# A change to a kernel

A Trainium2 kernel in Tile. Each change is traced through the code before it is run; then its result is given, and at the end why.

## The reference

~~~python
import numpy as np
import jax
import jax.numpy as jnp
def _softmax(x, axis=-1):
    return jax.nn.softmax(x, axis=axis)
def _gelu(x):
    return jax.nn.gelu(x, approximate=True)
def _silu(x):
    return jax.nn.silu(x)
def _sigmoid(x):
    return jax.nn.sigmoid(x)
def _layernorm(x, axis=-1, eps=1e-05):
    m = jnp.mean(x, axis=axis, keepdims=True)
    v = jnp.var(x, axis=axis, keepdims=True)
    return (x - m) / jnp.sqrt(v + eps)
def _scatter_add(tgt, idx, src, axis=0):
    return tgt.at[idx].add(src)
def _segment_sum(src, seg, n):
    return jax.ops.segment_sum(src, seg, n)
kernel_name = 'mk_adaln_d1_jaxref_r8_9aa6c8'
def setup_inputs(seed: int=0):
    np.random.seed(seed)
    _w = jnp.asarray
    def _L0_attn_setup():
        import jax, jax.numpy as jnp
        from jax import lax
        import numpy as np
        D_MODEL = 256
        D_INNER = 256
        D_STATE = 64
        NH = 32
        HEADDIM = D_INNER // NH
        D_CONV = 4
        CONV_DIM = D_INNER + 2 * NH * D_STATE
        IN_DIM = 2 * D_INNER + 2 * NH * D_STATE + NH
        B_SZ, L_SEQ = (2, 128)
        def segsum(a):
            T = a.shape[-1]
            strict = jnp.tril(jnp.ones((T, T), bool), -1)
            X = jnp.where(strict, a[..., :, None], 0.0)
            S = jnp.cumsum(X, axis=-2)
            keep = jnp.tril(jnp.ones((T, T), bool))
            return jnp.where(keep, S, -jnp.inf)
        key = jax.random.key(seed)
        ks = jax.random.split(key, 5)
        s = 0.02
        return {'u': jax.random.normal(ks[0], (B_SZ, L_SEQ, D_MODEL), jnp.float32), 'W_in': jax.random.normal(ks[1], (IN_DIM, D_MODEL), jnp.float32) * s, 'conv_w': jax.random.normal(ks[2], (CONV_DIM, 1, D_CONV), jnp.float32) * 0.2, 'conv_b': jnp.zeros((CONV_DIM,), jnp.float32), 'z_bias': jnp.zeros((D_INNER,), jnp.float32), 'D': jnp.ones((NH,), jnp.float32), 'W_out': jax.random.normal(ks[3], (D_MODEL, D_INNER), jnp.float32) * s}
    _L0_attn_in = _L0_attn_setup()
    def _L0_ffn_setup():
        import jax, jax.numpy as jnp
        import numpy as np
        B, S, D, H = (4, 256, 256, 1024)
        def fwht(x):
            orig_shape = x.shape
            n = orig_shape[-1]
            x = x.reshape(-1, n)
            h = 1
            while h < n:
                xb = x.reshape(-1, n // (2 * h), 2, h)
                a = xb[:, :, 0, :]
                b = xb[:, :, 1, :]
                x = jnp.stack([a + b, a - b], axis=2).reshape(-1, n)
                h *= 2
            scale = jnp.asarray(1.0 / np.sqrt(n), dtype=x.dtype)
            return (x * scale).reshape(orig_shape)
        key = jax.random.key(seed)
        kx, k1, k2, k3 = jax.random.split(key, 4)
        x = jax.random.normal(kx, (B, S, D), dtype=jnp.float32)
        W1 = jax.random.normal(k1, (H, D), dtype=jnp.float32) * (1.0 / np.sqrt(D))
        W2 = jax.random.normal(k2, (D, H), dtype=jnp.float32) * (1.0 / np.sqrt(H))
        W3 = jax.random.normal(k3, (H, D), dtype=jnp.float32) * (1.0 / np.sqrt(D))
        return {'x': x, 'W1': W1, 'W2': W2, 'W3': W3}
    _L0_ffn_in = _L0_ffn_setup()
    _L0_c = _w((lambda *s: np.random.randn(*s).astype(np.float32) * 0.05)(4, 256))
    _L0_wmod = _w((lambda *s: np.random.randn(*s).astype(np.float32) * 0.05)(256, 6 * 256) * 256 ** (-0.5))
    _d = {'L0_attn_u': _L0_attn_in['u'], 'L0_attn_W_in': _L0_attn_in['W_in'], 'L0_attn_conv_w': _L0_attn_in['conv_w'], 'L0_attn_conv_b': _L0_attn_in['conv_b'], 'L0_attn_z_bias': _L0_attn_in['z_bias'], 'L0_attn_D': _L0_attn_in['D'], 'L0_attn_W_out': _L0_attn_in['W_out'], 'L0_ffn_W1': _L0_ffn_in['W1'], 'L0_ffn_W2': _L0_ffn_in['W2'], 'L0_ffn_W3': _L0_ffn_in['W3'], 'L0_c': _L0_c, 'L0_wmod': _L0_wmod}
    _x0 = _d['L0_attn_u']
    _d['L0_attn_u'] = jax.random.normal(jax.random.fold_in(jax.random.key(seed), 1), (4, 512, 256), dtype=_x0.dtype)
    del _x0
    return _d
def reference(L0_attn_u, L0_attn_W_in, L0_attn_conv_w, L0_attn_conv_b, L0_attn_z_bias, L0_attn_D, L0_attn_W_out, L0_ffn_W1, L0_ffn_W2, L0_ffn_W3, L0_c, L0_wmod):
    def _L0_attn_ref(u, W_in, conv_w, conv_b, z_bias, D, W_out):
        import jax, jax.numpy as jnp
        from jax import lax
        import numpy as np
        D_MODEL = 256
        D_INNER = 256
        D_STATE = 64
        NH = 32
        HEADDIM = D_INNER // NH
        D_CONV = 4
        CONV_DIM = D_INNER + 2 * NH * D_STATE
        IN_DIM = 2 * D_INNER + 2 * NH * D_STATE + NH
        B_SZ, L_SEQ = (2, 128)
        def segsum(a):
            T = a.shape[-1]
            strict = jnp.tril(jnp.ones((T, T), bool), -1)
            X = jnp.where(strict, a[..., :, None], 0.0)
            S = jnp.cumsum(X, axis=-2)
            keep = jnp.tril(jnp.ones((T, T), bool))
            return jnp.where(keep, S, -jnp.inf)
        b, l, _ = u.shape
        proj = u @ W_in.T
        xBC, z, A_log = jnp.split(proj, [CONV_DIM, CONV_DIM + D_INNER], axis=-1)
        xc = lax.conv_general_dilated(xBC.transpose(0, 2, 1), conv_w, (1,), [(D_CONV - 1, 0)], feature_group_count=CONV_DIM)
        xBC = (xc + conv_b[None, :, None]).transpose(0, 2, 1)
        x, Bm, Cm = jnp.split(xBC, [D_INNER, D_INNER + NH * D_STATE], axis=-1)
        x = x.reshape(b, l, NH, HEADDIM)
        Bm = Bm.reshape(b, l, NH, D_STATE)
        Cm = Cm.reshape(b, l, NH, D_STATE)
        a = -jax.nn.softplus(A_log).transpose(0, 2, 1)
        Lm = jnp.exp(segsum(a))
        M = jnp.einsum('blhn,bshn,bhls->bhls', Cm, Bm, Lm)
        y = jnp.einsum('bhls,bshp->blhp', M, x)
        y = y + D[None, None, :, None] * x
        y = y.reshape(b, l, D_INNER)
        out = y * jax.nn.silu(z + z_bias) @ W_out.T
        return out
    def _L0_ffn_ref(x, W1, W2, W3):
        import jax, jax.numpy as jnp
        import numpy as np
        B, S, D, H = (4, 256, 256, 1024)
        def fwht(x):
            orig_shape = x.shape
            n = orig_shape[-1]
            x = x.reshape(-1, n)
            h = 1
            while h < n:
                xb = x.reshape(-1, n // (2 * h), 2, h)
                a = xb[:, :, 0, :]
                b = xb[:, :, 1, :]
                x = jnp.stack([a + b, a - b], axis=2).reshape(-1, n)
                h *= 2
            scale = jnp.asarray(1.0 / np.sqrt(n), dtype=x.dtype)
            return (x * scale).reshape(orig_shape)
        up_gate = jnp.einsum('bsd,hd->bsh', x, W1)
        up_lin = jnp.einsum('bsd,hd->bsh', x, W3)
        hidden = jax.nn.silu(up_gate) * up_lin
        hidden = fwht(hidden)
        out = jnp.einsum('bsh,dh->bsd', hidden, W2)
        return out
    x = L0_attn_u
    mod = (_silu(L0_c) @ L0_wmod).reshape(L0_c.shape[0], 6, 1, -1)
    sa, ca, ga, sb, cb, gb = (mod[:, 0], mod[:, 1], mod[:, 2], mod[:, 3], mod[:, 4], mod[:, 5])
    ga = (2 * (ga >= 0) - 1) * jnp.maximum(jnp.abs(ga), 0.25)
    gb = (2 * (gb >= 0) - 1) * jnp.maximum(jnp.abs(gb), 0.25)
    h = _layernorm(x, axis=-1) * (1 + ca) + sa
    x = x + ga * _L0_attn_ref(h, L0_attn_W_in, L0_attn_conv_w, L0_attn_conv_b, L0_attn_z_bias, L0_attn_D, L0_attn_W_out)
    h = _layernorm(x, axis=-1) * (1 + cb) + sb
    x = x + gb * _L0_ffn_ref(h, L0_ffn_W1, L0_ffn_W2, L0_ffn_W3)
    return x
_drawn_inputs = setup_inputs
def setup_inputs(seed=0):
    import zlib
    import numpy as np
    out = dict(_drawn_inputs(seed))
    spreads = {'L0_attn_conv_b': (0.0, 0.1), 'L0_attn_z_bias': (0.0, 0.1), 'L0_attn_D': (1.0, 0.2)}
    factors = {}
    for name, (base, spread) in spreads.items():
        noise = np.random.default_rng([zlib.crc32(name.encode()), seed]).standard_normal(out[name].shape)
        drawn = base * np.exp(spread * noise) if base else spread * noise
        out[name] = jnp.asarray(drawn.astype(out[name].dtype))
    for name, factor in factors.items():
        out[name] = (out[name] * factor).astype(out[name].dtype)
    return out
~~~

## The kernel

This version passes the check below.

~~~python
from contextlib import ExitStack
import ml_dtypes
import numpy as np
import concourse.bacc as bacc
import concourse.bass as bass
import concourse.tile as tile
from concourse import mybir
from concourse.bass_utils import run_bass_kernel_spmd
F32 = mybir.dt.float32
F32R = mybir.dt.float32r
BF16 = mybir.dt.bfloat16
AF = mybir.ActivationFunctionType
ALU = mybir.AluOpType
PSUM = bass.MemoryType.PSUM
DRAM = bass.MemoryType.DRAM
NB, S, DM = 4, 512, 256
NH, HD = 32, 8
Q = 64
NC = S // Q
HF = 1024
EPS = 1e-5
BF = ml_dtypes.bfloat16
def mamba_ffn(tc, ctx, u, c_t, wmod, win_t, cw, cb, zb, dsk, wo_t, w13_t, w2_t,
              k_ident, k_reset, k_dl, k_dr, k_had, out):
    nc = tc.nc
    ve, ac, gp, pe = nc.vector, nc.scalar, nc.gpsimd, nc.tensor
    E = ctx.enter_context
    NL = 6
    E(tc.manual_schedule(engines={mybir.EngineType.SP}))
    const = E(tc.tile_pool(name="const", bufs=1))
    wk = E(tc.tile_pool(name="wk", bufs=2))
    dram = E(tc.tile_pool(name="dram", bufs=1, space=DRAM))
    ps_p = E(tc.tile_pool(name="ps_p", bufs=3, space=PSUM))
    ps_m = E(tc.tile_pool(name="ps_m", bufs=3, space=PSUM))
    ps_1 = E(tc.tile_pool(name="ps_1", bufs=1, space=PSUM))
    later, now = {}, [0]
    def after(steps, fn, *args):
        later.setdefault(now[0] + steps, []).append(lambda: fn(*args))
    def tick(k):
        now[0] = k
        for fn in later.pop(k, []):
            fn()
    def cload(src, shape, name, eng=nc.scalar):
        t = const.tile(shape, F32, name=name)
        eng.dma_start(t, src)
        return t
    def work(shape, name, tag, bufs=2, dtype=F32):
        return wk.tile(shape, dtype, name=name, tag=tag, bufs=bufs)
    def mtile(shape, name):
        return ps_m.tile(shape, F32, name=name, tag="m")
    def ptile(name):
        return ps_p.tile([128, S], F32, name=name, tag="p")
    def load_x(which, b, src):
        t = work([128, 4, DM], f"x{which}{b}", "x", 1)
        nc.sync.dma_start(t, src)
        return t
    def tok_rows(ap):
        return ap.rearrange("(t p) d -> p t d", p=128)
    x_in = {0: load_x(0, 0, tok_rows(u[0]))}
    c_sb = cload(c_t.rearrange("(k p) b -> p k b", p=128), [128, 2, NB], "c_sb")
    ident = cload(k_ident, [128, 128], "ident")
    msc = const.tile([128, 8, NB], F32, name="msc")
    gdr = dram.tile([NB, 2, DM], F32, name="gdr")
    th = const.tile([128, 2, NB], F32, name="th")
    ac.activation(th, c_sb, AF.Tanh, scale=0.5)
    sc = const.tile([128, 2, NB], F32, name="sc")
    ve.scalar_tensor_tensor(sc, th, 1.0, c_sb, ALU.add, ALU.mult)
    ve.tensor_scalar(sc, sc, 0.5, None, ALU.mult)
    def load_mod(grp, eng, *tag):
        t = wms[grp] = work([128, 2, DM], f"wm{grp}", *tag)
        eng.dma_start(t, wmod[:, DM * grp : DM * grp + DM].rearrange("(k p) c -> p k c", p=128))
        return t
    wms = {}
    for grp in (0, 1):
        load_mod(grp, nc.scalar, "bt", 6)
    def modulation(which):
        pm = mtile([128, 4, NB], f"pm{which}")
        for w in range(2):
            wm = wms[3 * which + w]
            for k in range(2):
                for kk in range(2):
                    pe.matmul(pm[:, 2 * w + k], wm[:, kk, 128 * k : 128 * k + 128], sc[:, kk],
                              start=(kk == 0), stop=(kk == 1))
        ve.tensor_copy(msc[:, 4 * which : 4 * which + 2], pm[:, 0:2])
        ve.tensor_scalar(msc[:, 4 * which + 2 : 4 * which + 4], pm[:, 2:4], 1.0, None, ALU.add)
    def gates():
        pg = mtile([128, 512], "pg")
        for n, grp in enumerate((2, 5)):
            wm = wms[grp]
            for kk in range(2):
                pe.matmul(pg[:NB, 256 * n : 256 * n + 256], sc[:, kk], wm[:, kk],
                          start=(kk == 0), stop=(kk == 1))
        gr = work([NB, 512], "gr", "l", NL)
        sg = work([NB, 512], "sg", "l", NL)
        ve.tensor_scalar(sg, pg[:NB], 0.0, 2.0, ALU.is_ge, ALU.mult)
        ac.activation(gr, pg[:NB], AF.Abs)
        ve.tensor_scalar(gr, gr, 0.25, None, ALU.max)
        ve.scalar_tensor_tensor(gr, sg, -1.0, gr, ALU.add, ALU.mult)
        after(2, nc.sync.dma_start, gdr, gr.rearrange("b (n d) -> b n d", n=2))
    modulation(0)
    def load_gate(which, b):
        t = work([128, DM], f"gate{which}{b}", "gate")
        nc.sync.dma_start(t, bass.AP(gdr.tensor, gdr.offset + (2 * b + which) * DM, [[0, 128], [1, DM]]))
        return t
    reset = cload(k_reset, [128, 128], "reset")
    cw_sb = cload(cw, [128, 34, 4], "cw_sb")
    cb_sb = cload(cb, [128, 34], "cb_sb")
    zb_sb = cload(zb, [128, 2], "zb_sb")
    d_sb = cload(dsk, [128, 2], "d_sb")
    hzb = const.tile([128, 2], F32, name="hzb")
    gp.tensor_scalar(hzb, zb_sb, 0.5, None, ALU.mult)
    neghalf = const.tile([128, 4], F32, name="neghalf")
    gp.memset(neghalf, -0.5)
    xpad = const.tile([128, 2, NC, 4, 32], F32, name="xpad")
    sts = [const.tile([128, NC - 1, 4, 32], F32, name=f"sts{pp}") for pp in range(2)]
    xwz = const.tile([128, 4, 4, 2, 2, 16], F32, name="xwz")
    for t in [xpad, xwz] + sts:
        gp.memset(t, 0.0)
    dls = [const.tile([94, 8, 128], BF16, name=f"dl{n}") for n in range(2)]
    drs = [const.tile([94, 4, S], BF16, name=f"dr{n}") for n in range(2)]
    for t in dls:
        nc.scalar.dma_start(t, k_dl.unsqueeze(1).to_broadcast([94, 8, 128]))
    for t in drs:
        nc.scalar.dma_start(t, k_dr.unsqueeze(1).to_broadcast([94, 4, S]))
    def fetch(src, c0, width, name, tag="stage", bufs=3):
        ts = []
        for k in range(2):
            t = work([128, width], f"{name}{k}_{c0}", tag, bufs)
            nc.sync.dma_start(t, src[128 * k : 128 * k + 128, c0 : c0 + width])
            ts.append(t)
        return ts
    def split(dst, c0, width, ts):
        for k, t in enumerate(ts):
            d = dst[:, :, k, c0 : c0 + width]
            ve.tensor_copy(d[:, 0], t)
            gp.tensor_tensor(d[:, 1], t, d[:, 0].bitcast(F32), ALU.subtract)
    wa = const.tile([128, 2, 32], F32, name="wa")
    nc.sync.dma_start(wa, win_t[:, 512:544].rearrange("(k p) c -> p k c", p=128))
    wxz = {}
    wo = const.tile([128, 2, 2, DM], F32R, name="wo")
    wq = {}
    def fetch_quad(n, half, **kw):
        return fetch(win_t[:, 544 + 1024 * n : 544 + 1024 * n + 1024], 512 * half, 512, f"wq{n}", **kw)
    def split_quad(n, half, ts):
        if half == 0:
            wq[n] = work([128, 2, 2, 1024], f"wq{n}", "wq", 2, F32R)
        split(wq[n], 512 * half, 512, ts)
    def load_quad(n, half):
        split_quad(n, half, fetch_quad(n, half))
    def fetch_xz(i, **kw):
        return fetch(win_t[:, 256 * i : 256 * i + 256], 0, 256, f"wxz{i}", **kw)
    def split_xz(i, ts):
        wxz[i] = work([128, 2, 2, 256], f"wxz{i}", "wxz", 1, F32R)
        split(wxz[i], 0, 256, ts)
    def load_wo():
        for k in range(2):
            st = work([128, 512], f"wo{k}", "stage", 3)
            nc.sync.dma_start(st[:, :DM], wo_t[128 * k : 128 * k + 128])
            ve.tensor_scalar(st[:, :DM], st[:, :DM], 0.5, None, ALU.mult)
            ve.tensor_copy(wo[:, 0, k], st[:, :DM])
            gp.tensor_tensor(wo[:, 1, k], st[:, :DM], wo[:, 0, k].bitcast(F32), ALU.subtract)
    w2d = dram.tile([128, 8, 2, DM], F32, name="w2d")
    had = cload(k_had, [128, 128], "had")
    w2s = {}
    def prepare_w2(cc):
        src, dst = [work([128, 8, 64], f"w2{v}{cc}", "stage", 3) for v in "ab"]
        nc.sync.dma_start(src, w2_t[cc])
        for h in (1, 2, 4):
            v = "p (x two h) d -> p two x h d"
            s_, d_ = src.rearrange(v, two=2, h=h), dst.rearrange(v, two=2, h=h)
            ve.tensor_tensor(d_[:, 0], s_[:, 0], s_[:, 1], ALU.add)
            gp.tensor_tensor(d_[:, 1], s_[:, 0], s_[:, 1], ALU.subtract)
            src, dst = dst, src
        w2s[cc] = src
    def finish_w2(cc):
        src = w2s.pop(cc)
        ph = mtile([128, 8, 64], f"hd{cc}")
        pe.matmul(ph, had, src, start=True, stop=True)
        hi, lo = [work([128, 8, 64], f"w2{v}{cc}", "stage", 3, F32R) for v in ("hi", "lo")]
        ac.activation(hi, ph, AF.Copy)
        ve.tensor_tensor(lo, ph, hi.bitcast(F32), ALU.subtract)
        for v, t in enumerate((hi, lo)):
            after(1, nc.sync.dma_start, w2d[:, :, v, 64 * cc : 64 * cc + 64], t.bitcast(F32))
    PASSES = ((0, 0), (0, 1), (1, 0))
    def proj(ps, w, c0, ht):
        n = 0
        for k in range(2):
            for a, b in PASSES:
                pe.matmul(ps, w[:, a, k, c0 : c0 + 128], ht[k][:, b], start=(n == 0), stop=(n == 5))
                n += 1
    def normalize(b, which, x):
        mv = work([128, 4, 2], f"mv{which}{b}", "mv")
        rs = work([128, 4], f"rs{which}{b}", "rs")
        xn = work([128, 4, DM], f"xn{which}{b}", "xn", 1)
        for t in range(4):
            bs = work([128, 6], f"bs{which}{b}{t}", "bs")
            ve.bn_stats(bs, x[:, t])
            ve.bn_aggr(mv[:, t], bs)
        ve.tensor_scalar(rs, mv[:, :, 1], EPS, None, ALU.add)
        gp.tensor_tensor(rs, rs, neghalf, ALU.pow)
        for t in range(4):
            ve.tensor_scalar(xn[:, t], x[:, t], mv[:, t, 0:1], rs[:, t : t + 1], ALU.subtract, ALU.mult)
        return xn
    def modulate(b, which, xn):
        full, hts = [], []
        for k in range(2):
            pt = mtile([128, S], f"pt{which}{b}{k}")
            for t in range(4):
                pe.transpose(pt[:, 128 * t : 128 * t + 128], xn[:, t, 128 * k : 128 * k + 128], ident)
            sh = msc[:, 4 * which + k, b : b + 1]
            scl = msc[:, 4 * which + 2 + k, b : b + 1]
            f = work([128, S], f"hf{which}{b}{k}", "hf")
            ht = work([128, 2, S], f"ht{which}{b}{k}", "ht", 6, F32R)
            ac.activation(ht[:, 0], pt, AF.Identity, bias=sh, scale=scl)
            ve.tensor_scalar(f, pt, scl, sh, ALU.mult, ALU.add)
            ve.tensor_tensor(ht[:, 1], f, ht[:, 0].bitcast(F32), ALU.subtract)
            full.append(f)
            hts.append(ht)
        return full, hts
    def spill(name, tiles):
        d = dram.tile([128, 2, 2, S], F32, name=name)
        for k in range(2):
            after(2, nc.sync.dma_start, d[:, k], tiles[k].bitcast(F32))
        return d
    def refill(name, d):
        ts = []
        for k in range(2):
            t = work([128, 2, S], f"{name}{k}", "ht", 6, F32R)
            gp.dma_start(t, d[:, k])
            ts.append(t)
        return ts
    ht, htd, h2d, x2d, ygd = {}, {}, {}, {}, {}
    wdec, p_dr, p_dr3, p_end = {}, {}, {}, {}
    xns, fulls, phss, dfs = {}, {}, {}, {}
    def prologue(b, part):
        if part == 0:
            if b not in x_in:
                x_in[b] = load_x(0, b, tok_rows(u[b]))
            xns[b] = normalize(b, 0, x_in.pop(b))
        elif part == 1:
            fulls[b], ht[0, b] = modulate(b, 0, xns.pop(b))
            htd[b] = spill(f"htd{b}", ht[0, b])
        elif part == 2:
            full = fulls.pop(b)
            pa = mtile([128, 128], f"pa{b}")
            for k in range(2):
                for t in range(4):
                    pe.matmul(pa[32 * t : 32 * t + 32], wa[:, k], full[k][:, 128 * t : 128 * t + 128],
                              start=(k == 0), stop=(k == 1), skip_group_check=True, tile_position=(0, 32 * t))
            e = work([128, 128], f"spe{b}", "spe", 1)
            at = work([128, 128], f"at{b}", "at", 1)
            ac.activation(e, pa, AF.Abs)
            ve.tensor_scalar(at, pa, 0.0, -1.0, ALU.max, ALU.mult)
            ac.activation(e, e, AF.Exp, scale=-1.0)
            ac.activation(e, e, AF.Ln, bias=1.0)
            ve.tensor_tensor(at, at, e, ALU.subtract)
            phs = phss[b] = work([128, 128], f"phs{b}", "phs", 1)
            ve.tensor_tensor_scan(phs, reset, at, 0.0, ALU.mult, ALU.add)
            parts = work([128, 3, 128], f"parts{b}", "parts", 1, BF16)
            rest = work([128, 128], f"rest{b}", "at", 1)
            ve.tensor_copy(parts[:, 0], phs)
            ve.tensor_tensor(rest, phs, parts[:, 0], ALU.subtract)
            ve.tensor_copy(parts[:, 1], rest)
            ve.tensor_tensor(parts[:, 2], rest, parts[:, 1], ALU.subtract)
            p_dr3[b] = dram.tile([NH, 3, S], BF16, name=f"p3{b}")
            p_dr[b] = dram.tile([NH, S], F32, name=f"pd{b}")
            p_end[b] = dram.tile([NH, NC], F32, name=f"pend{b}")
            for t in range(4):
                nc.sync.dma_start(p_dr3[b][:, :, 128 * t : 128 * t + 128], parts[32 * t : 32 * t + 32])
            after(1, write_sums, b, phs)
        elif part == 3:
            phs = phss.pop(b)
            df = dfs[b] = work([128, 128], f"df{b}", "df", 1)
            p_c = phs.rearrange("p (c l) -> p c l", l=Q)
            ve.tensor_tensor(df.rearrange("p (c l) -> p c l", l=Q), p_c[:, :, Q - 1 :].to_broadcast([128, 2, Q]),
                             p_c, ALU.subtract)
            ac.activation(df, df, AF.Exp)
        else:
            pw = mtile([128, 128], f"pw{b}")
            pe.transpose(pw, dfs.pop(b), ident)
            wdec[b] = const.tile([128, 4, NH], F32, name=f"wd{b}")
            ac.activation(wdec[b].rearrange("p t h -> p (t h)"), pw, AF.Copy)
    def write_sums(b, phs):
        for t in range(4):
            nc.sync.dma_start(p_dr[b][:, 128 * t : 128 * t + 128], phs[32 * t : 32 * t + 32])
            nc.sync.dma_start(p_end[b][:, 2 * t : 2 * t + 2], phs[32 * t : 32 * t + 32, Q - 1 :: Q])
    def conv(ps, tl, dst):
        w = cw_sb[:, tl]
        ac.activation(dst, ps, AF.Identity, bias=cb_sb[:, tl : tl + 1], scale=w[:, 3:4])
        v = work([128, S], "cv", "cv", 3)
        ac.activation(v, ps, AF.Copy, scale=w[:, 0:1])
        ve.scalar_tensor_tensor(dst[:, 1:], ps[:, : S - 1], w[:, 2:3], dst[:, 1:], ALU.mult, ALU.add)
        ve.scalar_tensor_tensor(dst[:, 2:], ps[:, : S - 2], w[:, 1:2], dst[:, 2:], ALU.mult, ALU.add)
        gp.tensor_tensor(dst[:, 3:], dst[:, 3:], v[:, : S - 3], ALU.add)
    units = [(i, b) for i in range(2) for b in range(NB)]
    NP = 64
    def where(k):
        i, b = units[k // 8]
        return i, b, (k // 4) % 2, k % 4
    lts, bcs, ccs, bts, exs, xcs, xds, dcs, stt, pys, zts = {}, {}, {}, {}, {}, {}, {}, {}, {}, {}, {}
    def load_d(m):
        n, pp = divmod(m, 2)
        i, b = units[n]
        t = p_dr3[b]
        if pp == 0:
            for part in range(3):
                src = bass.AP(t.tensor, t.offset + (16 * i * 3 + part) * S, [[Q, NC], [3 * S, 16], [1, Q]])
                nc.sync.dma_start(dls[n % 2][64 + 8 * part : 72 + 8 * part], src)
        src = bass.AP(t.tensor, t.offset + (16 * i + 2 * pp) * 3 * S, [[S, 6], [12 * S, 4], [1, S]])
        nc.sync.dma_start(drs[pp][88:94], src)
    def prep_l(k):
        i, b, pp, g = where(k)
        pl = mtile([128, S], f"pl{k}")
        pe.matmul(pl, dls[k // 8 % 2][:, 2 * g + pp], drs[pp][:, g], start=True, stop=True)
        lts[k] = work([128, S], f"l{k}", "l", NL)
        ac.activation(lts[k], pl, AF.Exp)
    def project(k):
        i, b, pp, g = where(k)
        w = wq[2 * i + pp]
        tl = 2 + 8 * (2 * i + pp) + 2 * g
        for half, (dct, nm, nb) in enumerate(((bcs, "bc", 3), (ccs, "cc", 8))):
            pb = ptile(f"p{nm}{k}")
            proj(pb, w, 256 * g + 128 * half, ht[i, b])
            dct[k] = work([128, S], f"{nm}{k}", nm, nb)
            conv(pb, tl + half, dct[k])
    def attend(k):
        bc, cc, lt = bcs.pop(k), ccs[k], lts[k]
        pg = mtile([128, S], f"pG{k}")
        for c in range(NC):
            for j in range(2):
                r, l = slice(64 * j, 64 * j + 64), slice(Q * c, Q * c + Q)
                pe.matmul(pg[r, l], bc[r, l], cc[r, l], start=True, stop=True)
        ve.tensor_tensor(lt, pg, lt, ALU.mult)
        pt = mtile([128, 4, 128], f"bT{k}")
        for t in range(4):
            pe.transpose(pt[:, t], bc[:, 128 * t : 128 * t + 128], ident)
        bts[k] = work([128, 4, 128], f"bt{k}", "bt", 6)
        ac.activation(bts[k], pt, AF.Copy)
    def x_part1(n):
        i, b = units[n]
        ex = work([128, S], f"ex{n}", "ex")
        nc.sync.dma_start(ex, bass.AP(p_dr[b].tensor, p_dr[b].offset + 16 * i * S, [[S, 16], [0, 8], [1, S]]))
        ac.activation(ex, ex, AF.Exp)
        exs[n] = ex
        de = work([128, 16, NC], f"de{n}", "de", 1)
        for pp in range(2):
            nc.sync.dma_start(de[:, 8 * pp : 8 * pp + 8].rearrange("p (g j) c -> p g (j c)", j=2),
                              bass.AP(p_end[b].tensor, p_end[b].offset + (16 * i + 2 * pp) * NC,
                                      [[0, 128], [4 * NC, 4], [1, 2 * NC]]))
        ac.activation(de, de, AF.Exp)
        ve.memset(de[:, :, 0:1], 0.0)
        dc = dcs[n] = work([128, 16, HD, NC], f"dc{n}", "dc", 1)
        ac.activation(dc, de.unsqueeze(2).to_broadcast([128, 16, HD, NC]), AF.Copy)
        px = ptile(f"px{n}")
        proj(px, wxz[i], 0, ht[i, b])
        xcs[n] = work([128, S], f"xc{n}", "xc")
        conv(px, i, xcs[n])
    def x_part2(n):
        xds[n] = []
        for hf in range(2):
            xd = work([128, 4, 2, Q], f"xd{n}{hf}", "xd", 2)
            xch = xcs[n][:, 256 * hf : 256 * hf + 256].rearrange("p (c l) -> p c l", l=Q)
            ac.activation(xd, xch.unsqueeze(2).to_broadcast([128, 4, 2, Q]), AF.Copy)
            xds[n].append(xd)
    def x_part3(n):
        i, b = units[n]
        for hf, xd in enumerate(xds.pop(n)):
            pt = mtile([128, 4, 128], f"xt{n}{hf}")
            for c in range(4):
                pe.transpose(pt[:, c], xd[:, c].rearrange("p r l -> p (r l)"), ident)
            for pp in range(2):
                for j in range(2):
                    o = 8 * (2 * pp + j)
                    src = pt[64 * j : 64 * j + 64].rearrange("p c (g x) -> p c g x", g=4)[:, :, :, o : o + 8]
                    ve.tensor_copy(xpad[64 * j : 64 * j + 64, pp, 4 * hf : 4 * hf + 4, :, o : o + 8], src)
            for q in range(2):
                sl = slice(64 * q, 64 * q + 64)
                for t in range(2):
                    tt = 2 * hf + t
                    src = pt[sl, 2 * t + q].rearrange("p (a h x) -> p a h x", h=2, x=8)
                    dst = xwz[sl, tt, :, :, q].rearrange("p g a (h x) -> p (g a) h x", x=8)
                    wv = wdec[b][sl, tt, 16 * i : 16 * i + 16].rearrange("p (a h) -> p a h", h=2)
                    ve.tensor_tensor(dst, src, wv.unsqueeze(3).to_broadcast([64, 8, 2, 8]), ALU.mult)
    def states(m):
        pp = m % 2
        pst = mtile([128, 4, 128], f"ps{m}")
        for t in range(4):
            for g in range(4):
                pe.matmul(pst[32 * g : 32 * g + 32, t], xwz[:, t, g, pp].rearrange("p q x -> p (q x)"),
                          bts[4 * m + g][:, t], start=True, stop=True, tile_position=(0, 32 * g))
        for g in range(4):
            bts.pop(4 * m + g)
        stt[m] = work([128, 4, 128], f"st{m}", "st", 1)
        ac.activation(stt[m], pst, AF.Copy)
    def intra(m):
        n, pp = divmod(m, 2)
        if pp == 0:
            pys[n] = (ps_1.tile([128, S], F32, name=f"py{n}", tag="y"),
                      ps_1.tile([128, S], F32, name=f"pi{n}", tag="yi"))
        py = pys[n][0]
        for c in range(NC):
            for g in range(4):
                l = slice(Q * c, Q * c + Q)
                pe.matmul(py[32 * g : 32 * g + 32, l], xpad[:, pp, c, g], lts[4 * m + g][:, l],
                          start=(pp == 0 and c == 0), stop=(pp == 1), skip_group_check=True,
                          tile_position=(0, 32 * g))
        for g in range(4):
            lts.pop(4 * m + g)
    def turn_states(m):
        n, pp = divmod(m, 2)
        st = stt.pop(m)
        pt = mtile([128, 4, 16, NC], f"sT{m}")
        for t in range(4):
            pe.transpose(pt[:, :, :, 2 * t : 2 * t + 2].rearrange("p g x q -> p g q x"), st[:, t], ident)
        sn = work([128, 4, 16, NC], f"sn{m}", "xd", 2)
        ve.tensor_tensor_scan(sn.rearrange("p g x c -> p (g x c)"),
                              dcs[n][:, 8 * pp : 8 * pp + 8].rearrange("p h x c -> p (h x c)"),
                              pt.rearrange("p g x c -> p (g x c)"), 0.0, ALU.mult, ALU.add)
        for j in range(2):
            o, sl = 8 * (2 * pp + j), slice(64 * j, 64 * j + 64)
            ac.activation(sts[pp][sl, :, :, o : o + 8].rearrange("p c g x -> p g x c"),
                          sn[sl, :, 8 * j : 8 * j + 8, : NC - 1], AF.Copy)
    def inter(m):
        n, pp = divmod(m, 2)
        pi = pys[n][1]
        for c in range(1, NC):
            for g in range(4):
                l = slice(Q * c, Q * c + Q)
                pe.matmul(pi[32 * g : 32 * g + 32, l], sts[pp][:, c - 1, g], ccs[4 * m + g][:, l],
                          start=(pp == 0 and c == 1), stop=(pp == 1), skip_group_check=True,
                          tile_position=(0, 32 * g))
        for g in range(4):
            ccs.pop(4 * m + g)
    def gate_z(n):
        i, b = units[n]
        pz = ptile(f"pz{n}")
        proj(pz, wxz[i], 128, ht[i, b])
        zt = work([128, S], f"zt{n}", "zt", 1)
        zz = work([128, S], f"zz{n}", "zz", 1)
        ac.activation(zt, pz, AF.Tanh, bias=hzb[:, i : i + 1], scale=0.5)
        ac.activation(zz, pz, AF.Identity, bias=zb_sb[:, i : i + 1])
        ve.scalar_tensor_tensor(zt, zt, 1.0, zz, ALU.add, ALU.mult)
        zts[n] = zt
    def gate_y(n):
        i, b = units[n]
        ex, xc, zt = exs.pop(n), xcs.pop(n), zts.pop(n)
        py, pi = pys.pop(n)
        ve.tensor_tensor(ex[:, Q:], ex[:, Q:], pi[:, Q:], ALU.mult)
        ve.scalar_tensor_tensor(xc, xc, d_sb[:, i : i + 1], py, ALU.mult, ALU.add)
        gp.tensor_tensor(xc[:, Q:], xc[:, Q:], ex[:, Q:], ALU.add)
        gp.tensor_tensor(xc, xc, zt, ALU.mult)
        yg = work([128, 2, S], f"yg{n}", "yg", 1, F32R)
        ac.activation(yg[:, 0], xc, AF.Copy)
        gp.tensor_tensor(yg[:, 1], xc, yg[:, 0].bitcast(F32), ALU.subtract)
        return yg
    def out_project(b, ygs, ga, x):
        for t2 in range(2):
            po = mtile([128, 2, DM], f"po{b}{t2}")
            for t in range(2):
                tok = slice(128 * (2 * t2 + t), 128 * (2 * t2 + t) + 128)
                m = 0
                for k in range(2):
                    for a, w_ in PASSES:
                        pe.matmul(po[:, t], ygs[k][:, a, tok], wo[:, w_, k], start=(m == 0), stop=(m == 5))
                        m += 1
            tmp = work([128, 2, DM], f"ot{b}{t2}", "ot", 1)
            ve.tensor_tensor(tmp, po, ga.unsqueeze(1).to_broadcast([128, 2, DM]), ALU.mult)
            gp.tensor_tensor(x[:, 2 * t2 : 2 * t2 + 2], x[:, 2 * t2 : 2 * t2 + 2], tmp, ALU.add)
    ygt, gat = {}, {}
    def finish_unit(n, part):
        i, b = units[n]
        if part == 0:
            if i == 1:
                x_in[b] = load_x(1, b, tok_rows(u[b]))
                gat[b] = load_gate(0, b)
                ygt[0, b] = work([128, 2, S], f"yr{b}", "yr", 1, F32R)
                gp.dma_start(ygt[0, b], ygd[b])
            ygt[i, b] = gate_y(n)
            if i == 0:
                ygd[b] = dram.tile([128, 2, S], F32, name=f"ygd{b}")
                after(2, nc.sync.dma_start, ygd[b], ygt.pop((0, b)).bitcast(F32))
        elif i == 1 and part == 1:
            out_project(b, [ygt.pop((k, b)) for k in range(2)], gat.pop(b), x_in[b])
            x2d[b] = dram.tile([128, 4, DM], F32, name=f"x2d{b}")
            after(1, nc.sync.dma_start, x2d[b], x_in[b])
        elif i == 1 and part == 2:
            xns[b] = normalize(b, 1, x_in.pop(b))
        elif i == 1 and part == 3:
            _, h2 = modulate(b, 1, xns.pop(b))
            h2d[b] = spill(f"h2d{b}", h2)
    LOOK_P = 2
    def step(k):
        tick(k)
        m, r = divmod(k, 4)
        if r == 0 and m >= 1:
            states(m - 1)
            intra(m - 1)
        if k < NP:
            attend(k)
        if r == 1 and m >= 1:
            turn_states(m - 1)
        if r == 2 and m >= 1:
            inter(m - 1)
        n, r8 = divmod(k, 8)
        if k + 1 < NP:
            project(k + 1)
        if r == 2 and m + 1 < 16:
            load_d(m + 1)
        if k + LOOK_P < NP:
            prep_l(k + LOOK_P)
        if n < 8:
            if r8 == 1:
                x_part1(n)
            if r8 == 2:
                x_part2(n)
            if r8 == 3:
                x_part3(n)
            if r8 == 6:
                gate_z(n)
        if n >= 1 and r8 in (2, 3, 4, 5):
            finish_unit(n - 1, r8 - 2)
        if n + 1 < 8:
            i, b = units[n + 1]
            if r8 < 5 and i == 0:
                prologue(b, r8)
            if r8 == 4 and i == 1:
                ht[i, b] = refill(f"hr{b}", htd[b])
        if k == 1:
            split_quad(1, 0, q10)
        if k == 2:
            split_quad(1, 1, q11)
        if k in (27, 28, 31, 32):
            load_quad(*{27: (2, 0), 28: (2, 1), 31: (3, 0), 32: (3, 1)}[k])
        if k == 31:
            split_xz(1, fetch_xz(1))
        if k == 15:
            load_wo()
        if k in (17, 20):
            for grp in ((3, 4) if k == 17 else (2, 5)):
                load_mod(grp, nc.sync, "stage", 3)
        if k == 19:
            modulation(1)
        if k == 22:
            gates()
        if 36 <= k < 56 and k % 5 == 0:
            prepare_w2((k - 40) // 5)
        if 36 <= k < 60 and k % 5 == 3 and k > 38:
            finish_w2((k - 43) // 5)
        if k == 59:
            load_ffn(0, 0)
        if k == 61:
            load_ffn(0, 512)
        if k == 63:
            load_ffn(1, 0, 512)
    wf = {}
    def load_ffn(h, *c0s):
        if 0 in c0s:
            wf[h] = work([128, 2, 2, 1024], f"wf{h}", "wq", 2, F32R)
        for c0 in c0s:
            split(wf[h], c0, 512, fetch(w13_t[:, 1024 * h : 1024 * h + 1024], c0, 512, f"wf{h}"))
    early = dict(tag="cc", bufs=8)
    prologue(0, 0)
    q00 = fetch_quad(0, 0, **early)
    fxz = fetch_xz(0, **early)
    q01 = fetch_quad(0, 1, **early)
    q10 = fetch_quad(1, 0, **early)
    q11 = fetch_quad(1, 1)
    split_quad(0, 0, q00)
    prologue(0, 1)
    prologue(0, 2)
    load_d(0)
    project(0)
    prologue(0, 3)
    prologue(0, 4)
    split_xz(0, fxz)
    for k in range(LOOK_P):
        prep_l(k)
    split_quad(0, 1, q01)
    for k in range(NP):
        step(k)
    h2 = {0: refill("h20", h2d[0])}
    w2h = []
    def ffn_up(b, f):
        w = wf[f // 4]
        p1, p3 = ptile(f"f1{b}{f}"), ptile(f"f3{b}{f}")
        proj(p1, w, 256 * (f % 4), h2[b])
        proj(p3, w, 256 * (f % 4) + 128, h2[b])
        t = work([128, S], f"ft{b}{f}", "bt", 6)
        ac.activation(t, p1, AF.Tanh, scale=0.5)
        ve.scalar_tensor_tensor(t, t, 1.0, p1, ALU.add, ALU.mult)
        ve.tensor_tensor(t, t, p3, ALU.mult)
        hi = work([128, S], f"fh{b}{f}", "cc", 8, F32R)
        lo = work([128, S], f"fl{b}{f}", "cc", 8, F32R)
        ac.activation(hi, t, AF.Copy)
        gp.tensor_tensor(lo, t, hi.bitcast(F32), ALU.subtract)
        return hi, lo
    def ffn_down(b, f, hid, pds):
        for t in range(4):
            tok = slice(128 * t, 128 * t + 128)
            for m, (a, w_) in enumerate(PASSES):
                pe.matmul(pds[t // 2][:, t % 2], hid[a][:, tok], w2h[f][:, w_],
                          start=(f == 0 and t % 2 == 0 and m == 0), stop=(f == 7 and m == 2),
                          skip_group_check=True)
    def ffn_out(b, pds, gb, x2):
        for t2 in range(2):
            o = work([128, 2, DM], f"fo{b}{t2}", "ot", 1)
            ve.tensor_tensor(o, pds[t2], gb.unsqueeze(1).to_broadcast([128, 2, DM]), ALU.mult)
            gp.tensor_tensor(x2[:, 2 * t2 : 2 * t2 + 2], x2[:, 2 * t2 : 2 * t2 + 2], o, ALU.add)
            nc.sync.dma_start(out[b, 256 * t2 : 256 * t2 + 256].rearrange("(t p) d -> p t d", p=128),
                              x2[:, 2 * t2 : 2 * t2 + 2])
    LAG = 3
    hid, pds, x2, gb = {}, {}, {}, {}
    for s in range(8 * NB + LAG):
        tick(NP + s)
        if s == 0:
            states(15)
            intra(15)
        if s == 1:
            turn_states(15)
        if s == 2:
            inter(15)
        if s in (2, 3, 4, 5):
            finish_unit(7, s - 2)
        if s == 0:
            for f in range(8):
                t = work([128, 2, DM], f"w2h{f}", *(("l", NL) if f < NL else ("bc", 3)), F32R)
                gp.dma_start(t, w2d[:, f])
                w2h.append(t)
        if s < 8 * NB:
            hid[s] = ffn_up(s // 8, s % 8)
        if s >= LAG:
            b, f = divmod(s - LAG, 8)
            if f == 0:
                pds[b] = [ps_1.tile([128, 2, DM], F32, name=f"pd{v}{b}", tag=v) for v in ("y", "yi")]
            ffn_down(b, f, hid.pop(s - LAG), pds[b])
            if f == 4:
                x2[b], gb[b] = load_x(2, b, x2d[b]), load_gate(1, b)
            if f == 7:
                ffn_out(b, pds.pop(b), gb.pop(b), x2.pop(b))
        if s % 8 == 3 and s // 8 + 1 < NB:
            b = s // 8 + 1
            h2[b] = refill(f"h2{b}", h2d[b])
def _constants():
    p = np.arange(128)
    reset = np.tile((p % Q != 0).astype(np.float32), (128, 1))
    l, c = np.arange(S) % Q, np.arange(S) // Q
    dl = np.zeros((94, 128), BF)
    dl[:64] = np.arange(64)[:, None] == (p % Q)[None, :]
    dr = np.zeros((94, S), BF)
    dr[:64] = np.where(l[None, :] < np.arange(64)[:, None], -1e30, 0.0)
    for part in range(3):
        dr[64 + 8 * part : 72 + 8 * part] = -1.0 * (np.arange(NC)[:, None] == c[None, :])
        for j in range(2):
            dl[88 + 3 * j + part] = p // Q == j
    had = np.array([[1.0]])
    while had.shape[0] < 128:
        had = np.block([[had, had], [had, -had]])
    return dict(k_ident=np.eye(128, dtype=np.float32), k_reset=reset, k_dl=dl, k_dr=dr,
                k_had=(had / 64.0).astype(np.float32))
def kernel(L0_attn_u, L0_attn_W_in, L0_attn_conv_w, L0_attn_conv_b, L0_attn_z_bias, L0_attn_D, L0_attn_W_out,
           L0_ffn_W1, L0_ffn_W2, L0_ffn_W3, L0_c, L0_wmod):
    A = lambda v: np.ascontiguousarray(np.asarray(v))
    w_in = np.asarray(L0_attn_W_in)
    order = []
    for i in range(2):
        for pp in range(2):
            for g in range(4):
                for base in (256, 2304):
                    h = 16 * i + 4 * g + 2 * pp
                    order.append(base + 64 * h + np.arange(128))
    order = np.concatenate(order)
    z = 4352
    rows = np.concatenate([np.arange(128), z + np.arange(128), 128 + np.arange(128), z + 128 + np.arange(128),
                           np.arange(4608, 4640), order])
    crow = np.concatenate([np.arange(256), order])
    chan = lambda v: A(v.reshape(-1, 128).T)
    arrays = dict(
        u=A(L0_attn_u),
        c_t=A(np.asarray(L0_c).T),
        wmod=A(L0_wmod),
        win_t=A(w_in[rows].T),
        cw=A(np.asarray(L0_attn_conv_w)[crow, 0].reshape(34, 128, 4).transpose(1, 0, 2)),
        cb=chan(np.asarray(L0_attn_conv_b)[crow]),
        zb=chan(np.asarray(L0_attn_z_bias)),
        dsk=chan(np.repeat(np.asarray(L0_attn_D), HD)),
        wo_t=A(np.asarray(L0_attn_W_out).T),
        w13_t=A(np.stack([np.asarray(w).reshape(8, 128, DM) for w in (L0_ffn_W1, L0_ffn_W3)], 1).reshape(2 * HF, DM).T),
        w2_t=A(np.asarray(L0_ffn_W2).reshape(4, 64, 8, 128).transpose(0, 3, 2, 1)),
        **_constants(),
    )
    nc = bacc.Bacc("TRN2", target_bir_lowering=False, num_devices=1)
    aps = {n: nc.dram_tensor(n, v.shape, BF16 if v.dtype == BF else F32, kind="ExternalInput").ap() for n, v in arrays.items()}
    out = nc.dram_tensor("out_y", (NB, S, DM), F32, kind="ExternalOutput").ap()
    with tile.TileContext(nc, schedule_with_timeline_sim=True, auto_bufs=True) as tc:
        with ExitStack() as ctx:
            mamba_ffn(tc, ctx, out=out, **aps)
    nc.finalize()
    r = run_bass_kernel_spmd(nc, [arrays], core_ids=[0])
    return r.results[0]["out_y"]
~~~

## The check

Each version is built for the chip and then run in the instruction-level simulator with its race detector on. The run must end, and the outputs must be finite and agree with the reference within bounds. A version can fail by a data race, a semaphore race, a deadlock, NaN or inf, wrong values, a read of memory that it has not written, or a refusal by the build. The simulator fills memory that was never written with NaN and refuses most reads of bytes that still belong to an earlier tile. Tile gives a tile its slot at its first write; tiles of one tag take their slots in the order in which the code first writes them, while other ready work may be reordered; a deadlock over slots is found when the kernel is built. The race detector takes semaphore waits and drains, with what follows from them, as order. Queue order serves between TensorE's matmuls and transposes, except in the row-tile case below; on another engine it does not order a compute instruction's write after an earlier compute instruction's read, whatever the distance. It also counts as data races, when nothing orders them, two engines on one PSUM bank and 32-partition quadrant, reads included; two matmuls from different row tiles of one tiling mode into one bank and quadrant; and two Pool instructions in which different Q7 cores both read or both write the same 16 partitions, the cores being counted from each operand's start partition. A wait on an engine's compute instruction covers its earlier compute instructions. Most reads of SBUF or PSUM bytes last written under another tensor's name are refused, padding included.

## Change 1, to the kernel above

~~~diff
--- before.py
+++ after.py
@@ -50,22 +50,27 @@
         return ps_m.tile(shape, F32, name=name, tag="m")
     def ptile(name):
         return ps_p.tile([128, S], F32, name=name, tag="p")
-    def load_x(which, b, src):
+    def load_x(which, b, src, step=4):
         t = work([128, 4, DM], f"x{which}{b}", "x", 1)
-        nc.sync.dma_start(t, src)
+        for n in range(0, 4, step):
+            nc.sync.dma_start(t[:, n : n + step], src[:, n : n + step])
         return t
     def tok_rows(ap):
         return ap.rearrange("(t p) d -> p t d", p=128)
-    x_in = {0: load_x(0, 0, tok_rows(u[0]))}
+    x_in = {0: load_x(0, 0, tok_rows(u[0]), 1)}
+    neghalf = const.tile([128, 4], F32, name="neghalf")
+    gp.memset(neghalf, -0.5)
+    warm = const.tile([128, 4], F32, name="warm")
+    ac.activation(warm, neghalf, AF.Tanh)
     c_sb = cload(c_t.rearrange("(k p) b -> p k b", p=128), [128, 2, NB], "c_sb")
-    ident = cload(k_ident, [128, 128], "ident")
     msc = const.tile([128, 8, NB], F32, name="msc")
     gdr = dram.tile([NB, 2, DM], F32, name="gdr")
     th = const.tile([128, 2, NB], F32, name="th")
     ac.activation(th, c_sb, AF.Tanh, scale=0.5)
     sc = const.tile([128, 2, NB], F32, name="sc")
-    ve.scalar_tensor_tensor(sc, th, 1.0, c_sb, ALU.add, ALU.mult)
-    ve.tensor_scalar(sc, sc, 0.5, None, ALU.mult)
+    gp.tensor_tensor(sc, th, c_sb, ALU.mult)
+    gp.tensor_tensor(sc, sc, c_sb, ALU.add)
+    gp.tensor_scalar(sc, sc, 0.5, None, ALU.mult)
     def load_mod(grp, eng, *tag):
         t = wms[grp] = work([128, 2, DM], f"wm{grp}", *tag)
         eng.dma_start(t, wmod[:, DM * grp : DM * grp + DM].rearrange("(k p) c -> p k c", p=128))
@@ -73,6 +78,7 @@
     wms = {}
     for grp in (0, 1):
         load_mod(grp, nc.scalar, "bt", 6)
+    ident = cload(k_ident, [128, 128], "ident")
     def modulation(which):
         pm = mtile([128, 4, NB], f"pm{which}")
         for w in range(2):
@@ -108,9 +114,6 @@
     zb_sb = cload(zb, [128, 2], "zb_sb")
     d_sb = cload(dsk, [128, 2], "d_sb")
     hzb = const.tile([128, 2], F32, name="hzb")
-    gp.tensor_scalar(hzb, zb_sb, 0.5, None, ALU.mult)
-    neghalf = const.tile([128, 4], F32, name="neghalf")
-    gp.memset(neghalf, -0.5)
     xpad = const.tile([128, 2, NC, 4, 32], F32, name="xpad")
     sts = [const.tile([128, NC - 1, 4, 32], F32, name=f"sts{pp}") for pp in range(2)]
     xwz = const.tile([128, 4, 4, 2, 2, 16], F32, name="xwz")
@@ -182,12 +185,16 @@
         for v, t in enumerate((hi, lo)):
             after(1, nc.sync.dma_start, w2d[:, :, v, 64 * cc : 64 * cc + 64], t.bitcast(F32))
     PASSES = ((0, 0), (0, 1), (1, 0))
+    TERMS = [(0, 0, 0), (1, 0, 0), (0, 0, 1), (1, 0, 1), (0, 1, 0), (0, 1, 1)]
     def proj(ps, w, c0, ht):
-        n = 0
-        for k in range(2):
-            for a, b in PASSES:
-                pe.matmul(ps, w[:, a, k, c0 : c0 + 128], ht[k][:, b], start=(n == 0), stop=(n == 5))
-                n += 1
+        for n, (a, b, k) in enumerate(TERMS):
+            last[pe] = pe.matmul(ps, w[:, a, k, c0 : c0 + 128], ht[k][:, b], start=(n == 0), stop=(n == 5))
+    last = {}
+    def behind(*engines):
+        stack = ExitStack()
+        for e in engines:
+            stack.enter_context(tc.issue_after(last[e].ins))
+        return stack
     def normalize(b, which, x):
         mv = work([128, 4, 2], f"mv{which}{b}", "mv")
         rs = work([128, 4], f"rs{which}{b}", "rs")
@@ -197,7 +204,7 @@
             ve.bn_stats(bs, x[:, t])
             ve.bn_aggr(mv[:, t], bs)
         ve.tensor_scalar(rs, mv[:, :, 1], EPS, None, ALU.add)
-        gp.tensor_tensor(rs, rs, neghalf, ALU.pow)
+        last[gp] = gp.tensor_tensor(rs, rs, neghalf, ALU.pow)
         for t in range(4):
             ve.tensor_scalar(xn[:, t], x[:, t], mv[:, t, 0:1], rs[:, t : t + 1], ALU.subtract, ALU.mult)
         return xn
@@ -213,7 +220,7 @@
             ht = work([128, 2, S], f"ht{which}{b}{k}", "ht", 6, F32R)
             ac.activation(ht[:, 0], pt, AF.Identity, bias=sh, scale=scl)
             ve.tensor_scalar(f, pt, scl, sh, ALU.mult, ALU.add)
-            ve.tensor_tensor(ht[:, 1], f, ht[:, 0].bitcast(F32), ALU.subtract)
+            last[ve] = ve.tensor_tensor(ht[:, 1], f, ht[:, 0].bitcast(F32), ALU.subtract)
             full.append(f)
             hts.append(ht)
         return full, hts
@@ -245,7 +252,7 @@
             pa = mtile([128, 128], f"pa{b}")
             for k in range(2):
                 for t in range(4):
-                    pe.matmul(pa[32 * t : 32 * t + 32], wa[:, k], full[k][:, 128 * t : 128 * t + 128],
+                    last[pe] = pe.matmul(pa[32 * t : 32 * t + 32], wa[:, k], full[k][:, 128 * t : 128 * t + 128],
                               start=(k == 0), stop=(k == 1), skip_group_check=True, tile_position=(0, 32 * t))
             e = work([128, 128], f"spe{b}", "spe", 1)
             at = work([128, 128], f"at{b}", "at", 1)
@@ -261,7 +268,7 @@
             ve.tensor_copy(parts[:, 0], phs)
             ve.tensor_tensor(rest, phs, parts[:, 0], ALU.subtract)
             ve.tensor_copy(parts[:, 1], rest)
-            ve.tensor_tensor(parts[:, 2], rest, parts[:, 1], ALU.subtract)
+            last[ve] = ve.tensor_tensor(parts[:, 2], rest, parts[:, 1], ALU.subtract)
             p_dr3[b] = dram.tile([NH, 3, S], BF16, name=f"p3{b}")
             p_dr[b] = dram.tile([NH, S], F32, name=f"pd{b}")
             p_end[b] = dram.tile([NH, NC], F32, name=f"pend{b}")
@@ -489,6 +496,7 @@
             _, h2 = modulate(b, 1, xns.pop(b))
             h2d[b] = spill(f"h2d{b}", h2)
     LOOK_P = 2
+    AHEAD = 3
     def step(k):
         tick(k)
         m, r = divmod(k, 4)
@@ -502,14 +510,14 @@
         if r == 2 and m >= 1:
             inter(m - 1)
         n, r8 = divmod(k, 8)
-        if k + 1 < NP:
+        if AHEAD <= k + 1 < NP:
             project(k + 1)
         if r == 2 and m + 1 < 16:
             load_d(m + 1)
         if k + LOOK_P < NP:
             prep_l(k + LOOK_P)
         if n < 8:
-            if r8 == 1:
+            if r8 == 1 and n > 0:
                 x_part1(n)
             if r8 == 2:
                 x_part2(n)
@@ -525,6 +533,8 @@
                 prologue(b, r8)
             if r8 == 4 and i == 1:
                 ht[i, b] = refill(f"hr{b}", htd[b])
+        if k == 0:
+            prologue(0, 4)
         if k == 1:
             split_quad(1, 0, q10)
         if k == 2:
@@ -565,17 +575,24 @@
     q01 = fetch_quad(0, 1, **early)
     q10 = fetch_quad(1, 0, **early)
     q11 = fetch_quad(1, 1)
-    split_quad(0, 0, q00)
+    with behind(gp):
+        split_quad(0, 0, q00)
     prologue(0, 1)
+    with behind(gp, ve):
+        gp.tensor_scalar(hzb, zb_sb, 0.5, None, ALU.mult)
+        split_xz(0, fxz)
+        split_quad(0, 1, q01)
     prologue(0, 2)
     load_d(0)
-    project(0)
+    with behind(pe):
+        project(0)
+    for k in range(1, AHEAD):
+        project(k)
+    x_part1(0)
     prologue(0, 3)
-    prologue(0, 4)
-    split_xz(0, fxz)
-    for k in range(LOOK_P):
-        prep_l(k)
-    split_quad(0, 1, q01)
+    with behind(pe):
+        for k in range(LOOK_P):
+            prep_l(k)
     for k in range(NP):
         step(k)
     h2 = {0: refill("h20", h2d[0])}
@@ -605,7 +622,7 @@
         for t2 in range(2):
             o = work([128, 2, DM], f"fo{b}{t2}", "ot", 1)
             ve.tensor_tensor(o, pds[t2], gb.unsqueeze(1).to_broadcast([128, 2, DM]), ALU.mult)
-            gp.tensor_tensor(x2[:, 2 * t2 : 2 * t2 + 2], x2[:, 2 * t2 : 2 * t2 + 2], o, ALU.add)
+            (ve if b == NB - 1 else gp).tensor_tensor(x2[:, 2 * t2 : 2 * t2 + 2], x2[:, 2 * t2 : 2 * t2 + 2], o, ALU.add)
             nc.sync.dma_start(out[b, 256 * t2 : 256 * t2 + 256].rearrange("(t p) d -> p t d", p=128),
                               x2[:, 2 * t2 : 2 * t2 + 2])
     LAG = 3
~~~

### Trace

**1. The diff in order.**
- `load_x` gains `step`. The load of x(0) becomes four SP DMAs into tag "x"; other calls keep one.
- `neghalf` and its Pool memset move up. New tile `warm` takes a Tanh.
- `sc` is computed by three Pool instructions instead of two Vector ones.
- The `ident` load moves behind the two `load_mod` loads. The `hzb` write moves to the start-up code.
- `proj` walks `TERMS`. `last` and `behind` are added, and some instructions are recorded in `last`.
- `step`: `project(k + 1)` runs only from k+1 = 3, `x_part1` only for n > 0, and `prologue(0, 4)` runs at k = 0.
- Start-up: `split_quad`/`split_xz` are reordered, `project(0..2)` and `x_part1(0)` come before the loop, and `prep_l(0)` and `prep_l(1)` are placed behind PE.
- `ffn_out` adds on Vector for b = 3.

**2. x load and constants.** With step = 1, n = 0, 1, 2, 3 and `t[:, n : n + step]` against `src[:, n : n + step]` covers all four [128, 256] blocks. The sources `tok_rows(u[b])` and `x2d[b]` are both [128, 4, 256]. `warm` reads `neghalf` after `gp.memset(neghalf, -0.5)`, and nothing reads `warm`. `neghalf` still precedes the pow in `normalize`.

**3. `sc` on Pool.** The old value is (th + 1)·c·0.5; the new one is th·c, then + c, then ·0.5, which is equal. All operands are SBUF tiles starting at partition 0, so the Trainium skill's ban on PSUM for GpSimd is not touched. Each Pool core touches its own 16 partitions. `modulation(0)` reads `sc` after these writes under the same name.

**4. `TERMS` in `proj`.** Triples are (a, b, k). For k = 0: (0,0), (1,0), (0,1). For k = 1: (0,0), (1,0), (0,1). These are exactly the three `PASSES` pairs for both k, six matmuls, with start at n = 0 and stop at n = 5. The accumulation stays within one bank, so only the summing order changes.

**5. `last` and `behind`.** Is each key filled before use? `behind(gp)` follows `prologue(0, 0)`, where `last[gp] = gp.tensor_tensor(rs, rs, neghalf, ALU.pow)`. `behind(gp, ve)` follows `prologue(0, 1)`, where `modulate` sets `last[ve]`. `behind(pe)` follows `prologue(0, 2)`, which sets `last[pe]` at the `pa` matmuls; the second one follows `project`. `last = {}` is executed before any of these calls.

Could an edge close a cycle? The pow needs x(0), its statistics and `neghalf`, none of which depend on the weight splits. The last `modulate` subtract needs `xn`, `msc` and `ident`, again none of them a split. The edges point forward in code order.

**6. Weights for the early projections.** `project(0)` and `project(1)` use `wq[0]` columns 0..511 (c0 = 0, 128, 256, 384), written by `split_quad(0, 0, q00)`. `project(2)` uses columns 512..767, written by `split_quad(0, 1, q01)`, which now precedes it. `project(3)` at step 2 uses 768..1023. `project(4)` at step 3 uses `wq[1]`, whose half 0 is split at k = 1 and half 1 at k = 2. `px` needs `wxz[0]`, from `split_xz(0, fxz)` before it.

**7. Slots.** Tag "cc" has 8 slots, all filled by q00, fxz, q01 and q10 (2 each). `cc0..cc2` need three freed; six are freed by the splits standing before `project(0)`. `cc3` at step 2 and `cc4`, `cc5` follow, and q10 is freed at k = 1. `inter(0)` at step 6 consumes `cc0..cc3` before `project(7)` and `project(8)` want more.

Tag "bc" has 3 slots: `bc0`, `bc1`, `bc2` before the loop. `project(3)` at step 2 comes after `attend(0..2)`, which read them. The "p" PSUM tag has 3 bufs, and the tiles of `project` and `px` are each consumed inside their own `conv`. The slots suffice.

**8. `x_part1(0)` moved before the loop.** It opens with a DMA
`nc.sync.dma_start(ex, bass.AP(p_dr[b].tensor, p_dr[b].offset + 16 * i * S, ...))`
and then reads `p_end[b]` into `de`. Who has written `p_dr[0]` and `p_end[0]` by then? `prologue(0, 2)` creates both as DRAM tiles, and immediately writes only `p_dr3[0]`. The writer of the other two is `write_sums`, registered by `after(1, write_sums, b, phs)`.

`after` does `later.setdefault(now[0] + steps, [])`. At that moment `now` is `[0]`, so the key is 1. Entries are run only by `tick(k)` through `later.pop(k, [])`, and `tick` is called from `step(k)` and the final FFN loop. So `write_sums(0, phs)` is traced at the start of step 1.

Before the change, `x_part1(0)` ran at k = 1 with r8 == 1, after `tick(1)` in the same step, so the write came first. Now `x_part1(0)` is called between `project(2)` and `prologue(0, 3)`, ahead of `step(0)`.

**9. Does anything else close it?** Neither `write_sums` nor the `after(1, ...)` line is altered in the diff. No direct call of `write_sums` exists. `load_d(0)` touches only `p_dr3`. Dependency tracking follows the traced order: at the read there is no earlier writer, so there is nothing to wait for, and the later write only gets ordered after the read. SP is under `manual_schedule`, so the early read on that queue is not expected to move behind a write traced later.

For units 1 to 3 the order holds: `prologue(b, 2)` is at r8 = 2, its writes are at r8 = 3, and `x_part1(n)` comes at the next unit's r8 = 1.

**10. Form of the failure.** The bytes read are the whole of rows 0..15 of `p_dr[0]` ([16, 512] F32) and 16 rows of `p_end[0]`, none of them ever written. If the read were allowed through, NaN would pass through `ac.activation(ex, ex, AF.Exp)` and `dc` into `y`. The read itself is met first. A refusal during the build is also conceivable, but its substance would still be a read of an unwritten tile.

**11. Remaining places.** `prologue(0, 4)` at step 0 writes `wdec[0]`, read by `x_part3(0)` at step 3; `dfs[0]` is filled by `prologue(0, 3)` before the loop. `hzb` is first read by `gate_z(0)` at step 6, after its write. `ident` is loaded before `prologue(0, 1)` transposes with it. In `ffn_out` for b = 3 the Vector add has SBUF operands all starting at partition 0, and the store follows it as a tracked reader.

**12. Weighing.** The one fault found is certain on any schedule that respects the traced order: `x_part1(0)` loads `p_dr[0]` and `p_end[0]` before the deferred `write_sums` at tick 1. The forecast is a refused read of memory that was never written, with NaN as the lesser alternative naming.

Verdict before the run: it reads memory that it has not written, or goes out of bounds (chance of passing: 4 in 100).

### Result

The version produced NaN or inf.

~~~text
NonfiniteError: pd0_245 has 65536 nan elements, 100%
~~~

## Trying a fix

Step 8 found this fault. In the message, pd0_245 is `p_dr[0]`, and 65536 matches its 32 × 512 × 4 bytes, all NaN. A repair must trace `write_sums` for batch 0 before `x_part1(0)`, which keeps the early projection and mends `p_end[0]` too.

~~~diff
--- before.py
+++ after.py
@@ -275,5 +275,8 @@
             for t in range(4):
                 nc.sync.dma_start(p_dr3[b][:, :, 128 * t : 128 * t + 128], parts[32 * t : 32 * t + 32])
-            after(1, write_sums, b, phs)
+            if b == 0:
+                write_sums(b, phs)
+            else:
+                after(1, write_sums, b, phs)
         elif part == 3:
             phs = phss.pop(b)
~~~

The eight stores of `p_dr[0]` and `p_end[0]` now precede `load_d(0)` and `x_part1(0)` on SP, so both loads wait for tracked writes. They need only `phs`, whose chain depends on nothing later on SP, and no tile or slot is added. Batches 1 to 3 keep their deferral. The remaining risk is a fault hidden so far, in the `behind` edges or the slot order of the moved start-up work; that seems small. Chance of passing: 90 in 100.

The patched version passed the check.

The pass confirms that batch 0's sums must be stored before `x_part1(0)` loads them; the patched version was not run on a chip. The patch cures the order and keeps the early projection, giving up one deferral. The try's "32 × 512 × 4 bytes" misreads a message that counts elements: the tile holds 16384, and the `ex` load's 16·8·512 likely gives the number. The pass does not prove the `behind` edges separately.

## Why change 1 failed

The deciding rule is the check's: memory never written holds NaN. A read traced before any writer of its tile has no writer to wait for. In the kernel before change 1, `tick(1)` at the start of step 1 protected the `ex` and `de` loads, since it traced `write_sums` first.

A chip would be harmed (not run): by the code, `ex` and the decays in `de` would come from DRAM bytes not yet written.

The trace in hindsight. The forecast was right about the fault, not about the form it took. Step 8 decided it. Step 12 forecasts "a refused read of memory that was never written"; the run instead reported NaN. Step 10's "The read itself is met first" fits the message, which names `p_dr[0]`, the tile being read, and not a value computed from it. Step 9's "not expected to move behind a write traced later" rests on unprinted builder behaviour; the NaN shows that the read did come before the write. Step 10's doubt about a refusal in the build is settled: the message is a NaN report. The patched version's pass bears out step 11's finding of no further fault, as far as the check reaches.

To carry over. When a call is moved earlier in code that defers some of its writers, list each tile that the call reads and find the step at which its writer is actually traced, not where the tile is created.
